# A change to a kernel

A Trainium2 kernel in raw Bass. Each change is traced through the code before it is run; then its result is given, and at the end why.

## The inputs

From the reference program:

~~~python
kernel_name = 'mk_gnn_preln_d4_gnn_r32_8cab4d'
~~~

The reference program's inputs, by name, type and shape:

~~~text
x: float32 [3125, 32]
src: int32 [100000]
dst: int32 [100000]
edge_attr_16: float32 [100000, 16]
edge_attr_3: float32 [100000, 3]
edge_attr_4: float32 [100000, 4]
edge_attr_5: float32 [100000, 5]
edge_weight1: float32 [100000, 1]
node_vec: float32 [3125]
L0_gnn_W_edge: float32 [32, 32]
L0_gnn_b_edge: float32 [32]
L0_gnn_W_att: float32 [1, 512]
L0_gnn_b_att: float32 [1]
L0_gnn_W_lar: float32 [1, 8]
L0_gnn_b_lar: float32 [1]
L1_gnn_W: float32 [6, 8, 8]
L2_gnn_W_enc1: float32 [32, 64]
L2_gnn_b_enc1: float32 [64]
L2_gnn_W_hid: float32 [6, 64, 64]
L2_gnn_b_hid: float32 [6, 64]
L2_gnn_W_dec2: float32 [64, 32]
L2_gnn_b_dec2: float32 [32]
L2_gnn_W_dec3: float32 [32, 32]
L2_gnn_b_dec3: float32 [32]
L2_gnn_bn_gamma_hid: float32 [4, 64]
L2_gnn_bn_beta_hid: float32 [4, 64]
L2_gnn_bn_gamma_out: float32 [2, 32]
L2_gnn_bn_beta_out: float32 [2, 32]
L2_gnn_Wres_enc1: float32 [32, 64]
L2_gnn_bres_enc1: float32 [64]
L2_gnn_Wres_dec2: float32 [64, 32]
L2_gnn_bres_dec2: float32 [32]
L3_gnn_Wf1: float32 [80, 64]
L3_gnn_bf1: float32 [64]
L3_gnn_Wf2: float32 [64, 64]
L3_gnn_bf2: float32 [64]
L3_gnn_Wn1: float32 [64, 64]
L3_gnn_bn1: float32 [64]
L3_gnn_Wn2: float32 [64, 32]
L3_gnn_bn2: float32 [32]
~~~

## The kernel

This version passes the check below. Parts that the changes do not touch are left out, as marked.

~~~python
from contextlib import ExitStack, contextmanager
import concourse.bass as bass
import numpy as np
from concourse import mybir
F32 = mybir.dt.float32
F16 = mybir.dt.float16
I32 = mybir.dt.int32
U32 = mybir.dt.uint32
ALU = mybir.AluOpType
ACT = mybir.ActivationFunctionType
X = mybir.AxisListType.X
ds = bass.ds
P = 128
N = 3125
NB = -(-N // P)
NP = NB * P
E = 100000
J = 4
TS = J * P
T = -(-E // TS)
EC = T * J
D = 32
K8 = 8
HALF = NP // 2
BIG = 1.0e30
# ... lines 26 to 31 stand in the diff
GC = 8
GN = EC // GC // 2
JP = 2 * J
PS = JP * P
PN = T // 2
SL = 2
assert PN % SL == 0 and T % QT == 0 and EC % (2 * GC) == 0 and T % 2 == 0
PHASES = 6
class Tools:
    def __init__(self, nc, ctx, stage):
        self.nc, self.ctx, self.stage, self.sems = nc, ctx, stage, []
    def sb(self, name, shape, dt=F32):
        return self.ctx.enter_context(self.nc.sbuf_tensor(f"{self.stage}_{name}", shape, dt))
    def ps(self, name, shape, dt=F32):
        return self.ctx.enter_context(self.nc.psum_tensor(f"{self.stage}_{name}", shape, dt))
    def sem(self, name):
        self.sems.append(self.ctx.enter_context(self.nc.semaphore(f"{self.stage}_{name}")))
        return self.sems[-1]
# ... lines 50 to 59 left out
class Chain:
    def __init__(self, eng, sem):
        self.eng, self.sem, self.n = eng, sem, 0
# ... lines 63 to 67 left out
def bcast(ap, shape):
    return ap.broadcast_to(shape)
def setup(nc, g, a, dr):
    with stage_tools(nc, "setup") as t:
# ... lines 72 to 83 left out
        ids = g.ids
# ... lines 85 to 235 left out
def edge_logits(nc, g, a, dr):
    with stage_tools(nc, "logit") as t:
        s_load, s_w = t.sem("loaded"), t.sem("weights")
        s_p1, s_sq1, s_r1 = t.sem("spread"), t.sem("squared1"), t.sem("bases1")
        s_z2, s_sq2, s_r2 = t.sem("features"), t.sem("squared2"), t.sem("bases2")
        s_wr, s_wd, s_at, s_ev = t.sem("half_weighed"), t.sem("weighed"), t.sem("summed"), t.sem("copied")
# ... lines 242 to 252 left out
        with nc.Block() as block:
# ... lines 254 to 296 left out
            def _(e):
# ... lines 298 to 304 left out
                def step(i, par, last=False):
                    for q in range(QT):
# ... lines 307 to 309 left out
                        for h in range(2):
                            e.activation(r2[:, s, h, :], z2[s][:, h, :], ACT.Square, bias=bias2[:, h:h + 1],
                                         scale=1.0 / DENOM).then_inc(s_sq2, 1)
# ... lines 313 to 322 left out
            def _(e):
                e.wait_ge(s_w, 7)
                e.sem_inc(s_at, 2)
                def expand(i):
                    e.matmul(p1[:, :], spread[:, :], ea[:, ds(i * TS, TS)], start=True, stop=True).then_inc(s_p1, 1)
# ... lines 328 to 332 left out
                def weigh(n, par, q):
                    e.wait_ge(s_wd, n + 3)
                    e.matmul(pa[par][:, :], pick[:, q, :], wd[:, q % 2, :], start=(q == 0), stop=(q == QT - 1)).then_inc(s_at, 1)
                def step(i, par, last=False):
                    for q in range(QT):
# ... lines 338 to 342 left out
                        if q == 0 and not last:
                            e.wait_ge(s_sq1, i + 1)
                            expand(i + 1)
                        if q == 0:
                            e.wait_ge(s_ev, i + 1)
                        if q > 0:
                            weigh(n - 1, par, q - 1)
                    weigh(i * QT + QT - 1, par, QT - 1)
                expand(0)
                with e.Fori(0, QN // 2, 1) as k:
# ... lines 353 to 359 stand in the diff
        e.wait_ge(s_slot[h][1], k + 1)
        e.sem_inc(s_claim, 1)
        e.tensor_copy(idx[:, h, :], g.src_i[:, ds(c * GC, GC)]).then_inc(s_idx, 1)
        e.wait_ge(s_idx, c + 1)
        e.sem_inc(s_claim, 1)
        for j in range(GC):
            e.indirect_dma_start(slots[:, h, j, :], None, table,
                                 bass.IndirectOffsetOnAxis(ap=idx[:, h, j:j + 1].bitcast(U32), axis=0)).then_inc(s_slot[h][0], 16)
    def keep(c, k, h):
        e.wait_ge(s_slot[h][0], 16 * GC * (k + 1))
        e.sem_inc(s_claim, 1)
        e.tensor_copy(everything[:, ds(c * GC, GC), :], slots[:, h, :, 0:width]).then_inc(s_kept, 2)
        e.wait_ge(s_kept, 2 * (c + 1))
        e.sem_inc(s_slot[h][1], 1)
    e.sem_inc(s_slot[0][1], 1)
# ... lines 375 to 380 stand in the diff
        keep(2 * i - 1, i - 1, 1)
        fetch(2 * i + 1, i, 1)
    keep(2 * GN - 2, GN - 1, 0)
    keep(2 * GN - 1, GN - 1, 1)
def tile_range(e, g, b):
    return (e.value_load(g.bounds[0:1, ds(b, 1)], min_val=0, max_val=T - 1),
            e.value_load(g.bounds[0:1, ds(b + NB, 1)], min_val=0, max_val=T))
class Count:
    def __init__(self, e, name, most):
        self.e, self.most = e, most
        self.reg = e.alloc_register(name)
        e.reg_mov(self.reg, 0)
    def now(self):
# ... lines 394 to 399 stand in the diff
    with stage_tools(nc, "count") as t:
        s_slot = [(g.rows_landed[0][h], t.sem(f"free{h}")) for h in range(2)]
        s_claim, s_kept = t.sem("claim"), t.sem("kept")
        s_oh, s_used, s_sum, s_ev, s_out, s_st = (t.sem(n) for n in (
            "onehot", "used", "summed", "copied", "landed", "stored"))
        s_z, s_turn = t.sem("zeros"), t.sem("turn")
        slots = t.sb("slots", [P, 2, GC, AW])
        ohs = t.sb("ohs", [P, J, NP], F16)
        ohd = t.sb("ohd", [P, J, P], F16)
        zero = t.sb("zero", [1, 512], F16)
        row = t.sb("row", [P, 2, NP], F16)
        degc = t.sb("degc", [P, NB, CB])
        acc = t.ps("acc", [P, CB, 512])
        with nc.Block() as block:
# ... lines 414 to 417 left out
            def _(e):
                e.memset(zero[:, :], 0.0).then_inc(s_z, 1)
                v = Count(e, "v", VISITS)
                with e.Fori(0, NB, 1) as b:
                    lo, hi = tile_range(e, g, b)
                    with e.Fori(lo, hi, 1) as tt:
                        n = v.now()
                        for j in range(J):
                            e.wait_ge(s_used, n * J + j + 1)
                            e.tensor_scalar(ohd[:, j, :], g.ids16[:, ds(b * P, P)], g.dst_c[:, ds(tt * J + j, 1)], None, ALU.is_equal).then_inc(s_oh, 1)
# ... lines 428 to 430 left out
            def _(e):
# ... lines 432 to 434 left out
                with e.Fori(0, NB, 1) as b:
                    lo, hi = tile_range(e, g, b)
# ... lines 437 to 452 left out
                    e.matmul(acc[:, CB - 1, 0:P], zero[0:1, 0:P], zero[0:1, 0:P], start=False, stop=True,
                             skip_group_check=True).then_inc(s_sum, 1)
# ... lines 455 to 478 left out
def pair_range(e, g, b):
    lo, hi = tile_range(e, g, b)
    return e.snap(lo // 2, min_val=0, max_val=T // 2 - 1), e.snap((hi + 1) // 2, min_val=0, max_val=T // 2)
def raw_logits(nc, g, a, dr, G, raw):
    bf = mybir.dt.bfloat16
# ... lines 484 to 520 left out
def block_range(e, g, pair, turn):
    e.sem_inc(turn, 1)
    both = e.value_load(g.pair_blocks[0:1, ds(pair, 1)], min_val=0, max_val=32 * NB + NB - 1)
    return e.snap(both % 32, min_val=0, max_val=NB - 1), e.snap(both // 32, min_val=0, max_val=NB)
# ... lines 525 to 530 left out
def maxima(nc, g, dr, best):
    with stage_tools(nc, "amax") as t:
        s_in = [t.sem(f"inputs{s}") for s in range(SL)]
        s_free = [t.sem(f"free{s}") for s in range(SL)]
        s_z, s_v, s_turn = t.sem("start"), t.sem("steps"), t.sem("turn")
        raw_b, dstb = t.sb("raw_b", [P, SL, PS]), t.sb("dstb", [P, SL, PS], F16)
        pen, dump, top = t.sb("pen", [P, 2, PS], mybir.dt.bfloat16), t.sb("dump", [P, PS]), t.sb("top", [P, 1])
        with nc.Block() as block:
            @block.sync
            def _(e):
                for s in range(SL):
                    e.sem_inc(s_free[s], 1)
                def step(i, s, last):
                    tt = i * SL + s
                    e.wait_ge(s_free[s], i + 1)
                    e.dma_start(raw_b[:, s, :], dr["raw"][ds(tt, 1), :].partition_broadcast(P)).then_inc(s_in[s], 16)
                    e.dma_start(dstb[:, s, :], dr["dst16"][ds(tt, 1), :].partition_broadcast(P)).then_inc(s_in[s], 16)
                pairs(e, step)
            @block.vector
            def _(e):
                e.memset(best[:, :], -0.1 * BIG).then_inc(s_z, 1)
                e.memset(top[:, :], -BIG).then_inc(s_z, 1)
                e.wait_ge(s_z, 2)
                v = Count(e, "amax_v", VISITS)
                def step(i, s, last):
                    lo, hi = block_range(e, g, i * SL + s, s_turn)
                    e.wait_ge(s_in[s], i * 32 + 32)
                    e.sem_inc(s_turn, 1)
                    with e.Fori(lo, hi, 1) as b:
                        n = v.now()
                        e.tensor_scalar(pen[:, s % 2, :], dstb[:, s, :], g.node_c[:, ds(b, 1)], -BIG,
                                        ALU.not_equal, ALU.mult).then_inc(s_v, 1)
                        e.wait_ge(s_v, n * 3 + 1)
                        e.sem_inc(s_turn, 1)
                        e.tensor_tensor_reduce(dump[:, :], raw_b[:, s, :], pen[:, s % 2, :], 1.0, -BIG,
                                               ALU.add, ALU.max, top[:, :]).then_inc(s_v, 1)
                        e.wait_ge(s_v, n * 3 + 2)
                        e.tensor_tensor(best[:, ds(b, 1)], best[:, ds(b, 1)], top[:, :], ALU.max).then_inc(s_v, 1)
                        e.wait_ge(s_v, n * 3 + 3)
                        e.sem_inc(s_turn, 1)
                        v.up()
                    e.sem_inc(s_free[s], 1)
# ... lines 573 to 593 stand in the diff
                for s in range(SL):
                    e.sem_inc(s_free[s], 1)
                def step(i, s, last):
                    e.wait_ge(s_free[s], i + 1)
                    e.dma_start(dstb[:, s, :], dr["dst16"][ds(i * SL + s, 1), :].partition_broadcast(P)).then_inc(s_in[s], 16)
                pairs(e, step)
            @block.vector
            def _(e):
                e.memset(zero[:, :], 0.0).then_inc(s_z, 1)
                c = Chain(e, s_p)
                c(e.tensor_copy(part[:, :, 0], best[:, :]))
                c(e.tensor_tensor(rest[:, :], best[:, :], part[:, :, 0], ALU.subtract))
                c(e.tensor_copy(part[:, :, 1], rest[:, :]))
# ... lines 607 to 707 stand in the diff
def scatter(nc, g, dr, G, sums, harmonics=None, table=None):
    width = H9 * D if harmonics is not None else D + 1
    with stage_tools(nc, "scatter1" if harmonics is not None else "scatter0") as t:
        s_oh = [t.sem(f"onehot{s}") for s in range(2)]
        s_used = [t.sem(f"used{s}") for s in range(2)]
        s_z, s_sum, s_ev, s_load, s_turn = (t.sem(n) for n in (
            "zeros", "summed", "copied", "loaded", "turn"))
        s_slot = [(g.rows_landed[1][h], t.sem(f"free{h}")) for h in range(2)]
        s_claim, s_kept = t.sem("claim"), t.sem("kept")
        oh = t.sb("oh", [P, 2, J, P])
        zero = t.sb("zero", [1, 512], F16)
        if harmonics is not None:
            prod = t.sb("prod", [P, 2, J, H9, D])
            sh = t.sb("sh", [P, EC, H9])
            slots = t.sb("slots", [P, 2, GC, D])
        acc = t.ps("acc", [P, 512])
        with nc.Block() as block:
            if harmonics is not None:
                @block.sync
                def _(e):
# ... lines 728 to 740 stand in the diff
                        n = v.now()
                        for s in range(2):
                            e.wait_ge(s_used[s], n + 1)
                            for j in range(J):
                                m = e.tensor_scalar(oh[:, s, j, :], g.ids[:, ds(b * P, P)], g.dst_c[:, ds((u * 2 + s) * J + j, 1)], None,
                                                    ALU.is_equal)
                                if harmonics is None and j == J - 1:
                                    m.then_inc(s_oh[s], 1)
                            if harmonics is not None:
                                if s == 0:
                                    e.wait_ge(s_kept, u * 2 + 2)
                                c0 = (u * 2 + s) * J
                                e.tensor_tensor(prod[:, s, :, :, :],
                                                bcast(G[:, ds(c0, J), :].unsqueeze(2), [P, J, H9, D]),
# ... lines 755 to 760 stand in the diff
                e.sem_inc(s_used[0], 1)
                e.sem_inc(s_used[1], 1)
                v = Count(e, f"{t.stage}_pe", VISITS)
                with e.Fori(0, NB, 1) as b:
                    lo, hi = pair_range(e, g, b)
                    e.wait_ge(s_ev, b + 1)
                    e.matmul(acc[:, 0:width], zero[0:1, 0:P], zero[0:1, 0:width], start=True, stop=False, skip_group_check=True)
                    with e.Fori(lo, hi, 1) as u:
                        n = v.now()
                        for s in range(2):
                            e.wait_ge(s_oh[s], n + 1)
                            for j in range(J):
                                if harmonics is not None:
                                    rows = prod[:, s, j, :, :].rearrange("p c f -> p (c f)")
                                else:
                                    rows = G[:, ds((u * 2 + s) * J + j, 1), :].rearrange("p a f -> p (a f)")
                                m = e.matmul(acc[:, 0:width], oh[:, s, j, :], rows, start=False, stop=False, skip_group_check=True)
                            m.then_inc(s_used[s], 1)
                        v.up()
                    e.matmul(acc[:, 0:1], zero[0:1, 0:P], zero[0:1, 0:1], start=False, stop=True,
# ... lines 781 to 790 stand in the diff
        m, v, sq = t.sb("mean", [P, NB]), t.sb("var", [P, NB]), t.sb("sq", [P, NB, D])
        den, mix = t.sb("den", [P, NB]), t.sb("mix", [P, NB, D])
        with nc.Block() as block:
            root = [0, 0]
            @block.vector
            def _(e):
                c = Chain(e, s_v)
                if sums is not None:
                    c(e.tensor_scalar(den[:, :], sums[:, :, D], 1e-8, None, ALU.add))
                    c(e.reciprocal(den[:, :], den[:, :]))
# ... lines 801 to 812 left out
            def _(e):
                if table is not None:
                    e.wait_ge(s_v, root[1])
                    e.dma_start(table.rearrange("(b p) f -> p b f", p=P), g.h[:, :, :]).then_inc(s_out, 16)
                    e.wait_ge(s_out, 16)
def mix_products(nc, g, a, sums, mixed):
    with stage_tools(nc, "mix") as t:
        s_load, s_w, s_pe, s_a, s_out, s_v = (t.sem(n) for n in ("loaded", "weights", "turned", "copied", "mixed", "kept"))
# ... lines 821 to 824 left out
        with nc.Block() as block:
# ... lines 826 to 837 left out
            def _(e):
                for b in range(NB):
# ... lines 840 to 842 left out
                    e.activation(turned[:, b % 2, :, :].rearrange("p q n -> p (q n)"), pt[b % 2][:, :], ACT.Copy).then_inc(s_a, 1)
            @block.tensor
            def _(e):
                e.wait_ge(s_w, 1)
# ... lines 847 to 853 left out
                for b in range(NB):
                    if b >= 2:
                        e.wait_ge(s_a, b - 1)
                    for q in range(3):
                        m = e.transpose(pt[b % 2][:, q * P:(q + 1) * P], sums[:, b, q * BW:(q + 1) * BW], g.ident[:, :])
                    m.then_inc(s_pe, 1)
                    if b:
# ... lines 861 to 867 stand in the diff
    SG = [(s, min(8, NB - s)) for s in range(0, NB, 8)]
    with stage_tools(nc, "turn") as t:
        s_ld = [t.sem(f"loaded{i}") for i in range(2)]
        s_t, s_ea, s_ev, s_one, s_deg, s_id = (t.sem(n) for n in ("turned", "copied_a", "copied_v", "ones", "degree", "diagonal"))
        row = t.sb("row", [P, 2, NP], F16)
        one = t.sb("one", [P, 1], F16)
        pt = [t.ps(f"pt{i}", [P, 8, P], F16) for i in range(4)]
        pd = t.ps("pd", [P, NB])
        zero = t.sb("zero", [1, P], F16)
        with nc.Block() as block:
# ... lines 878 to 884 left out
            def _(e):
                e.wait_ge(s_one, 2)
                e.matmul(pd[:, :], zero[0:1, :], zero[0:1, 0:NB], start=True, stop=False, skip_group_check=True)
                for b in range(NB):
                    e.wait_ge(s_ld[b % 2], 16 * (b // 2 + 1))
                    for k, (s0, n) in enumerate(SG):
                        if b:
                            e.wait_ge(s_ea if k % 2 else s_ev, 2 * b if k >= 2 else 2 * b - 1)
# ... lines 893 to 929 left out
def gcn(nc, g, stage, CT, z, fin, weights, outs):
    fo = sum(w.shape[1] for w in weights)
    with stage_tools(nc, stage) as t:
        s_v, s_a, s_w, s_agg, s_ev, s_y, s_yv, s_b = (t.sem(n) for n in (
            "vector", "scalar", "weights", "aggregated", "copied", "mixed", "used", "bias"))
        zs = t.sb("zs", [P, NB, fin])
        parts = t.sb("parts", [P, NB, 2 * fin], F16)
# ... lines 937 to 940 left out
        py = [t.ps(f"py{i}", [P, 4, fo]) for i in range(2)]
# ... lines 942 to 1019 left out
        part, part2 = t.sb("part", [P, w]), t.sb("part2", [P, w])
# ... lines 1021 to 1023 left out
        pm, pv = t.ps("pm", [P, w]), t.ps("pv", [P, w])
# ... lines 1025 to 1067 left out
        py = [t.ps(f"py{i}", [P, fo]) for i in range(2)]
# ... lines 1069 to 1105 left out
def residual_gcn(nc, g, a, dr):
    with stage_tools(nc, "l2") as t:
# ... lines 1108 to 1124 left out
        linear(nc, g, "dec2_res", Mv, HID, a["Wres_dec2"], a["bres_dec2"], B[:, :, 0:D])
        gcn(nc, g, "dec2", CT, Mv, HID, [a["W_dec2"]], [(a["b_dec2"], A[:, :, 0:D], False)])
        batchnorm(nc, g, "dec2_bn", A[:, :, 0:D], D, a["gamma_out"][0], a["beta_out"][0], B[:, :, 0:D], B[:, :, 0:D])
        gcn(nc, g, "dec3", CT, B[:, :, 0:D], D, [a["W_dec3"]], [(a["b_dec3"], A[:, :, 0:D], False)])
        batchnorm(nc, g, "dec3_bn", A[:, :, 0:D], D, a["gamma_out"][1], a["beta_out"][1], A[:, :, HID - D:], B[:, :, 0:D])
        next_layer(nc, g, a, "layer3", dr["table1"], mixed=A[:, :, HID - D:])
ED = 16
FH = 2 * HID
def edge_flows(nc, g, a, dr, sums):
    bf = mybir.dt.bfloat16
# ... lines 1135 to 1142 stand in the diff
        idx = t.sb("idx", [P, SL, JP], I32)
# ... lines 1144 to 1150 stand in the diff
        SB = -(-NB * HID // 512)
        acc = t.ps("acc", [P, SB * 512])
        with nc.Block() as block:
            @block.gpsimd
            def _(e):
                def step(i, s, last):
                    e.wait_ge(s_pre[s], i + 1)
                    e.sem_inc(s_claim, 1)
                    e.tensor_copy(idx[:, s, :], g.src_i[:, ds((i * SL + s) * JP, JP)]).then_inc(s_idx, 1)
                    e.wait_ge(s_idx, i * SL + s + 1)
                    e.sem_inc(s_claim, 1)
# ... lines 1162 to 1167 left out
            def _(e):
                e.wait_ge(s_z, 3)
                e.dma_start(W[0:ED, :], a["Wf1_edge"]).then_inc(s_ld, 16)
                def load(tt, s):
                    e.dma_start(dstb[:, s, :], dr["dst16"][ds(tt, 1), :].partition_broadcast(P)).then_inc(s_in[s], 16)
                    e.dma_start(xin[0:ED, s, :, :], a["edge_attr_16"][ds(tt, 1), :, :, :]
                                .rearrange("a k j p -> (a k) j p")).then_inc(s_in[s], 16)
                def store(tt, s):
                    e.wait_ge(s_lo, tt + 3)
# ... lines 1177 to 1189 left out
                for s in range(SL):
                    store(PN - SL + s, s)
                    stored(PN - SL + s)
            @block.vector
            def _(e):
                e.memset(zero[:, :], 0.0).then_inc(s_z, 1)
                e.memset(xin[:, :, :, :], 0.0).then_inc(s_z, 1)
                e.memset(W[:, :], 0.0).then_inc(s_z, 1)
# ... lines 1198 to 1213 stand in the diff
                        masks(*((i, s + 1) if s < SL - 1 else (i + 1, 0)))
                    e.wait_ge(s_ph, tt + 1)
# ... lines 1216 to 1230 stand in the diff
                masks(0, 0)
                pairs(e, step)
            @block.scalar
            def _(e):
                e.sem_inc(s_act, 6)
                def step(i, s, last):
                    tt = i * SL + s
                    e.wait_ge(s_stf, tt + 1)
                    e.wait_ge(s_lo, tt + 1)
                    e.wait_ge(s_hfree, tt + 1)
                    e.wait_ge(s_pre[s], i + 2)
                    e.activation(hl[:, s % 2, :, 0:HID], pre[:, s % 2, :, HID:], ACT.Relu).then_inc(s_act, 1)
                    e.activation(r2[:, s % 2, :, :], pre[:, s % 2, :, HID:], ACT.Relu, scale=LOW).then_inc(s_act, 1)
                    e.activation(hid[:, s % 2, :, :], pre[:, s % 2, :, 0:HID], ACT.Relu).then_inc(s_act, 1)
                pairs(e, step)
                e.wait_ge(s_sum, 1)
                e.activation(sums[:, :, :], acc[:, 0:NB * HID].rearrange("p (b f) -> p b f", f=HID), ACT.Copy).then_inc(s_ev, 1)
                e.wait_ge(s_ev, 1)
            @block.tensor
# ... lines 1250 to 1262 stand in the diff
                    for k in range(2):
                        e.matmul(ph[s % 2][:, k * J:(k + 1) * J, :], zero[0:1, 0:P], zero[0:1, :], start=True, stop=False,
# ... lines 1265 to 1281 stand in the diff
                    tt = i * SL + s
# ... lines 1283 to 1298 stand in the diff
                e.matmul(acc[:, 0:1], zero[0:1, 0:P], zero[0:1, 0:1], start=False, stop=True,
                         skip_group_check=True).then_inc(s_sum, 1)
def backward_sums(nc, g, a, dr, back):
    with stage_tools(nc, "back") as t:
        s_ld = [t.sem(f"loaded{i}") for i in range(SL)]
        s_free = [t.sem(f"free{i}") for i in range(SL)]
        s_oh, s_used, s_z, s_sum, s_ev = (t.sem(n) for n in ("onehot", "used", "zeros", "summed", "copied"))
        hl = t.sb("hl", [P, SL, JP * FH], F16)
        ohs = t.sb("ohs", [P, J, NP], F16)
        zero = t.sb("zero", [1, 512], F16)
        acc = t.ps("acc", [P, CB, 512])
        with nc.Block() as block:
            @block.sync
            def _(e):
                def step(i, s, last):
                    e.wait_ge(s_free[s], i + 1)
                    e.dma_start(hl[:, s, :], dr["hidden"][ds(i * SL + s, 1), :, :].rearrange("a p n -> (a p) n")).then_inc(s_ld[s], 16)
                pairs(e, step)
            @block.vector
            def _(e):
                e.memset(zero[:, :], 0.0).then_inc(s_z, 1)
                def step(i, s, last):
                    for j in range(JP):
                        c = (i * SL + s) * JP + j
                        e.wait_ge(s_used, c + 1)
                        e.tensor_scalar(ohs[:, j % J, 0:N + 1], g.ids16[:, 0:N + 1], g.src_f[:, ds(c, 1)], None,
                                        ALU.is_equal).then_inc(s_oh, 1)
# ... lines 1326 to 1328 left out
            def _(e):
# ... lines 1330 to 1347 left out
                e.matmul(acc[:, CB - 1, 0:1], zero[0:1, 0:P], zero[0:1, 0:1], start=False, stop=True,
                         skip_group_check=True).then_inc(s_sum, 1)
# ... lines 1350 to 1355 left out
def node_flows(nc, g, a, fwd, back, res):
    with stage_tools(nc, "node_flow") as t:
        s_ld, s_t, s_a, s_y, s_v, s_w = (t.sem(n) for n in ("loaded", "turned", "copied", "mixed", "vector", "weights"))
# ... lines 1359 to 1362 left out
        py = [t.ps(f"py{i}", [P, HID]) for i in range(2)]
# ... lines 1364 to 1410 left out
    bf = mybir.dt.bfloat16
    with stage_tools(nc, "l3") as t:
        s_ld, s_v, s_ids, s_st = t.sem("loaded"), t.sem("vector"), t.sem("ids"), t.sem("stored")
        g.src_i, g.dst_c, g.src_f = t.sb("src_i", [P, EC], I32), t.sb("dst_c", [P, EC]), t.sb("src_f", [P, EC])
        g.ids, g.ids16, g.pd3 = t.sb("ids", [P, NP]), t.sb("ids16", [P, NP], F16), t.sb("pd3", [P, NB, 3, FH], bf)
        sums, res = t.sb("sums", [P, NB, HID]), t.sb("res", [P, NB, HID])
# ... lines 1417 to 1486 left out
    for idx, (le, ln, lo) in enumerate(combos):
# ... lines 1488 to 1518 left out
        g.node_c = t.sb("node_c", [P, NB])
# ... lines 1520 to 1527 left out
        g.src_i, g.dst_c, g.src_f = te.sb("src_i", [P, EC], I32), te.sb("dst_c", [P, EC]), te.sb("src_f", [P, EC])
        g.ids = te.sb("ids", [P, NP])
# ... lines 1530 to 1549 left out
                sums = t1.sb("sums", [P, NB, H9 * D])
                mixed = t1.sb("mixed", [P, NB, D])
                G = t1.sb("G", [P, EC, D])
# ... lines 1553 to 1570 left out
    def rows(v, n, fill=0):
# ... lines 1572 to 1626 left out
~~~

## The check

Each version is built for the chip and then run in the instruction-level simulator with its race detector on. The run must end, and the outputs must be finite and agree with the reference within bounds. A version can fail by a data race, a semaphore race, a deadlock, NaN or inf, wrong values, a read of memory that it has not written, or a refusal by the build. The simulator fills memory that was never written with NaN and refuses most reads of bytes that still belong to an earlier tile. The race detector takes semaphore waits and drains, with what follows from them, as order. Queue order serves between TensorE's matmuls and transposes, except in the row-tile case below; on another engine it does not order a compute instruction's write after an earlier compute instruction's read, whatever the distance. It also counts as data races, when nothing orders them, two engines on one PSUM bank and 32-partition quadrant, reads included; two matmuls from different row tiles of one tiling mode into one bank and quadrant; and two Pool instructions in which different Q7 cores both read or both write the same 16 partitions, the cores being counted from each operand's start partition. A wait on an engine's compute instruction covers its earlier compute instructions. Most reads of SBUF or PSUM bytes last written under another tensor's name are refused, padding included.

## Change 1, to the kernel above

~~~diff
--- before.py
+++ after.py
@@ -26,6 +26,7 @@
 EPS = 1e-5
 GRID = np.linspace(-2.0, 2.0, K8, dtype=np.float32)
 DENOM = float(GRID[1] - GRID[0])
+LOW = 4096.0
 QT = 4
 QN = T // QT
 AW = 36
@@ -353,7 +354,7 @@
                     step(2 * k, 0)
                     step(2 * k + 1, 1)
                 step(QN - 1, 0, True)
-def node_gather(e, t, g, table, width, slots, everything, s_slot, s_claim, s_kept):
+def node_gather(e, t, g, table, width, slots, everything, s_slot, s_claim, s_kept, keeper=None):
     idx = t.sb("idx", [P, 2, GC], I32)
     s_idx = t.sem("idx")
     def fetch(c, k, h):
@@ -375,6 +376,11 @@
     e.sem_inc(s_slot[1][1], 1)
     fetch(0, 0, 0)
     fetch(1, 0, 1)
+    if keeper is not None:
+        with e.Fori(1, GN, 1) as i:
+            fetch(2 * i, i, 0)
+            fetch(2 * i + 1, i, 1)
+        return
     with e.Fori(1, GN, 1) as i:
         keep(2 * i - 2, i - 1, 0)
         fetch(2 * i, i, 0)
@@ -394,6 +400,22 @@
         return self.e.snap(self.reg, min_val=0, max_val=self.most)
     def up(self):
         self.e.reg_add(self.reg, self.reg, 1)
+def keep_rows(e, width, slots, everything, s_slot, s_kept):
+    with e.Fori(0, GN, 1) as i:
+        for h in range(2):
+            e.wait_ge(s_slot[h][0], 16 * GC * (i + 1))
+            e.activation(everything[:, ds((2 * i + h) * GC, GC), :], slots[:, h, :, 0:width], ACT.Copy).then_inc(s_kept, 2)
+            e.wait_ge(s_kept, 2 * (2 * i + h + 1))
+            e.sem_inc(s_slot[h][1], 1)
+class Range:
+    def __init__(self, e, name):
+        self.e, self.lo, self.hi = e, e.alloc_register(f"{name}_lo"), e.alloc_register(f"{name}_hi")
+    def load(self, g, pair, turn):
+        lo, hi = block_range(self.e, g, pair, turn)
+        self.e.reg_mov(self.lo, lo)
+        self.e.reg_mov(self.hi, hi)
+    def blocks(self):
+        return self.e.Fori(self.e.snap(self.lo, min_val=0, max_val=NB - 1), self.e.snap(self.hi, min_val=0, max_val=NB), 1)
 VISITS = NB * T
 CB = -(-NP // 512)
 def count_and_gather(nc, g, a, dr, G):
@@ -573,21 +595,23 @@
                 pairs(e, step)
 def weighted_sums(nc, g, dr, raw, G, best, sums):
     bf = mybir.dt.bfloat16
-    SB = -(-NB * HID // 512)
+    SB = -(-NB * 2 * D // 512)
     with stage_tools(nc, "weigh") as t:
-        s_in = [t.sem(f"inputs{s}") for s in range(SL)]
-        s_free = [t.sem(f"free{s}") for s in range(SL)]
-        s_z, s_p, s_mask, s_mused, s_pm, s_w, s_wf, s_exp, s_oh, s_oused, s_sum, s_ev, s_turn = (t.sem(n) for n in (
-            "zeros", "parts", "mask", "mask_used", "picked", "difference", "steps", "weights", "onehot", "onehot_used",
+        s_in, s_free, s_mask, s_mused, s_oh, s_oused = ([t.sem(f"{n}{s}") for s in range(SL)] for n in (
+            "inputs", "free", "mask", "mask_used", "onehot", "onehot_used"))
+        s_z, s_p, s_pm, s_w, s_wf, s_exp, s_wg, s_hi, s_lo, s_rfree, s_sum, s_ev, s_turn = (t.sem(n) for n in (
+            "zeros", "parts", "picked", "difference", "steps", "weights", "weighed", "high", "low", "rows_used",
             "summed", "copied", "turn"))
         zero, part, rest = t.sb("zero", [1, 512], bf), t.sb("part", [P, NB, 3], bf), t.sb("rest", [P, NB])
-        dstb, mask = t.sb("dstb", [P, SL, PS], F16), t.sb("mask", [P, JP, P], bf)
-        me, w = t.sb("me", [P, 2, JP]), t.sb("w", [P, SL, JP])
-        oh = t.sb("oh", [P, JP, P])
-        pm = [t.ps(f"pm{i}", [P, JP, 4]) for i in range(2)]
-        acc = t.ps("acc", [P, SB * 512])
-        def after(i, s, n):
-            return (i, s + n) if s + n < SL else (i + 1, s + n - SL)
+        dstb, mask = t.sb("dstb", [P, SL, PS], F16), t.sb("mask", [P, SL, JP, P], bf)
+        me, w = t.sb("me", [P, SL, JP]), t.sb("w", [P, SL, JP])
+        wg, scaled = t.sb("wg", [P, JP, D + 1]), t.sb("scaled", [P, JP, D + 1])
+        rows = t.sb("rows", [P, SL, JP, 2, D + 1], F16)
+        oh = t.sb("oh", [P, SL, JP, P], F16)
+        high = t.sb("high", [P, NB, 2 * D])
+        den = t.sb("den", [P, NB, 2])
+        pm = [t.ps(f"pm{i}", [P, JP, 4]) for i in range(SL)]
+        acc, acd = t.ps("acc", [P, SB * 512]), t.ps("acd", [P, NB, 2])
         with nc.Block() as block:
             @block.sync
             def _(e):
@@ -607,101 +631,125 @@
                 c(e.tensor_tensor(rest[:, :], rest[:, :], part[:, :, 1], ALU.subtract))
                 c(e.tensor_copy(part[:, :, 2], rest[:, :]))
                 e.sem_inc(s_wf, 4)
-                vm, vo = Count(e, "weigh_masks", VISITS), Count(e, "weigh_onehots", VISITS)
+                e.sem_inc(s_lo, 1)
+                vm, vo = ([Count(e, f"weigh_{n}{s}", VISITS) for s in range(SL)] for n in ("masks", "onehots"))
+                own = [Range(e, f"weigh_v{s}") for s in range(SL)]
                 def masks(i, s):
-                    lo, hi = block_range(e, g, i * SL + s, s_turn)
+                    own[s].load(g, i * SL + s, s_turn)
                     e.wait_ge(s_in[s], i * 16 + 16)
                     e.sem_inc(s_turn, 1)
-                    with e.Fori(lo, hi, 1) as b:
-                        n = vm.now()
-                        e.wait_ge(s_mused, n + 1)
-                        e.tensor_scalar(mask[:, :, :], dstb[:, s, :].rearrange("p (j n) -> p j n", j=JP), g.node_c[:, ds(b, 1)],
-                                        None, ALU.is_equal).then_inc(s_mask, 1)
-                        vm.up()
-                    e.wait_ge(s_mask, vm.now())
+                    with own[s].blocks() as b:
+                        n = vm[s].now()
+                        e.wait_ge(s_mused[s], n + 1)
+                        e.tensor_scalar(mask[:, s, :, :], dstb[:, s, :].rearrange("p (j n) -> p j n", j=JP), g.node_c[:, ds(b, 1)],
+                                        None, ALU.is_equal).then_inc(s_mask[s], 1)
+                        vm[s].up()
+                    e.wait_ge(s_mask[s], vm[s].now())
                     e.sem_inc(s_free[s], 1)
                 def difference(i, s):
                     tt = i * SL + s
                     e.wait_ge(s_pm, tt + 1)
-                    e.tensor_reduce(me[:, s % 2, :], pm[s % 2][:, :, 0:3], X, ALU.add).then_inc(s_wf, 1)
+                    e.tensor_reduce(me[:, s, :], pm[s][:, :, 0:3], X, ALU.add).then_inc(s_wf, 1)
                     e.wait_ge(s_wf, tt * 2 + 5)
-                    e.tensor_tensor(w[:, s, :], raw[:, ds(tt * JP, JP)], me[:, s % 2, :], ALU.subtract).then_inc(s_wf, 1)
+                    e.tensor_tensor(w[:, s, :], raw[:, ds(tt * JP, JP)], me[:, s, :], ALU.subtract).then_inc(s_wf, 1)
                     e.wait_ge(s_wf, tt * 2 + 6)
                     e.tensor_scalar(w[:, s, :], w[:, s, :], 0.0, None, ALU.min).then_inc(s_w, 1)
                 def step(i, s, last):
                     tt = i * SL + s
+                    e.wait_ge(s_exp, tt + 1)
+                    e.tensor_tensor(wg[:, :, :], G[:, ds(tt * JP, JP), :], bcast(w[:, s, :].unsqueeze(2), [P, JP, D + 1]),
+                                    ALU.mult).then_inc(s_wg, 1)
+                    with own[s].blocks() as b:
+                        n = vo[s].now()
+                        e.wait_ge(s_oused[s], n + 1)
+                        for j in range(JP):
+                            m = e.tensor_scalar(oh[:, s, j, :], g.ids16[:, ds(b * P, P)], g.dst_c[:, ds(tt * JP + j, 1)],
+                                                None, ALU.is_equal)
+                        m.then_inc(s_oh[s], 1)
+                        vo[s].up()
+                    e.wait_ge(s_hi, tt * 2 + 2)
+                    e.scalar_tensor_tensor(rows[:, s, :, 1, :], rows[:, s, :, 0, :], -LOW, scaled[:, :, :],
+                                           ALU.mult, ALU.add).then_inc(s_lo, 1)
                     if not last:
-                        masks(*after(i, s, 2))
-                    if not last or s < SL - 1:
-                        difference(*after(i, s, 1))
-                    lo, hi = block_range(e, g, tt, s_turn)
-                    e.wait_ge(s_exp, tt + 1)
-                    e.sem_inc(s_turn, 1)
-                    with e.Fori(lo, hi, 1) as b:
-                        n = vo.now()
-                        e.wait_ge(s_oused, n + 1)
-                        for j in range(JP):
-                            m = e.tensor_scalar(oh[:, j, :], g.ids[:, ds(b * P, P)], g.dst_c[:, ds(tt * JP + j, 1)],
-                                                w[:, s, j:j + 1], ALU.is_equal, ALU.mult)
-                        m.then_inc(s_oh, 1)
-                        vo.up()
+                        masks(i + 1, s)
+                    if not last or s == 0:
+                        difference(*((i, 1) if s == 0 else (i + 1, 0)))
                 masks(0, 0)
                 masks(0, 1)
                 difference(0, 0)
                 pairs(e, step)
+                e.wait_ge(s_ev, 2)
+                e.scalar_tensor_tensor(sums[:, :, 0:D], high[:, :, D:], 1.0 / LOW, high[:, :, 0:D], ALU.mult, ALU.add).then_inc(s_p, 1)
+                e.scalar_tensor_tensor(sums[:, :, D], den[:, :, 1], 1.0 / LOW, den[:, :, 0], ALU.mult, ALU.add).then_inc(s_p, 1)
+                e.wait_ge(s_p, 7)
             @block.scalar
             def _(e):
+                def exp(tt, s):
+                    e.wait_ge(s_w, tt + 1)
+                    e.activation(w[:, s, :], w[:, s, :], ACT.Exp).then_inc(s_exp, 1)
                 def step(i, s, last):
-                    e.wait_ge(s_w, i * SL + s + 1)
-                    e.activation(w[:, s, :], w[:, s, :], ACT.Exp).then_inc(s_exp, 1)
+                    tt = i * SL + s
+                    e.wait_ge(s_wg, tt + 1)
+                    e.wait_ge(s_rfree, tt + 1)
+                    e.wait_ge(s_lo, tt + 1)
+                    e.activation(rows[:, s, :, 0, :], wg[:, :, :], ACT.Copy).then_inc(s_hi, 1)
+                    e.activation(scaled[:, :, :], wg[:, :, :], ACT.Copy, scale=LOW).then_inc(s_hi, 1)
+                    if not last or s == 0:
+                        exp(tt + 1, 1 - s)
+                exp(0, 0)
                 pairs(e, step)
                 e.wait_ge(s_sum, 1)
-                e.activation(sums[:, :, :], acc[:, 0:NB * HID].rearrange("p (b f) -> p b f", f=HID)[:, :, 0:D + 1],
-                             ACT.Copy).then_inc(s_ev, 1)
-                e.wait_ge(s_ev, 1)
+                e.activation(high[:, :, :], acc[:, 0:NB * 2 * D].rearrange("p (b f) -> p b f", f=2 * D), ACT.Copy).then_inc(s_ev, 1)
+                e.activation(den[:, :, :], acd[:, :, :], ACT.Copy).then_inc(s_ev, 1)
             @block.tensor
             def _(e):
                 e.wait_ge(s_z, 1)
                 e.wait_ge(s_p, 5)
-                e.sem_inc(s_mused, 1)
-                e.sem_inc(s_oused, 1)
+                for s in range(SL):
+                    e.sem_inc(s_mused[s], 1)
+                    e.sem_inc(s_oused[s], 1)
+                e.sem_inc(s_rfree, 2)
                 for k in range(SB):
                     e.matmul(acc[:, 512 * k:512 * k + 512], zero[0:1, 0:P], zero[0:1, :], start=True, stop=False,
                              skip_group_check=True)
-                vm, vo = Count(e, "weigh_picks", VISITS), Count(e, "weigh_sums", VISITS)
+                e.matmul(acd[:, :, :], zero[0:1, 0:P], zero[0:1, 0:2 * NB], start=True, stop=False, skip_group_check=True)
+                vm, vo = ([Count(e, f"weigh_{n}{s}", VISITS) for s in range(SL)] for n in ("picks", "sums"))
+                own = [Range(e, f"weigh_pe{s}") for s in range(SL)]
                 def picks(i, s):
-                    tt = i * SL + s
-                    lo, hi = block_range(e, g, tt, s_turn)
-                    e.wait_ge(s_wf, tt * 2 + 2)
-                    e.matmul(pm[s % 2][:, :, :], zero[0:1, 0:P], zero[0:1, 0:4 * JP], start=True, stop=False, skip_group_check=True)
-                    with e.Fori(lo, hi, 1) as b:
-                        n = vm.now()
-                        e.wait_ge(s_mask, n + 1)
+                    own[s].load(g, i * SL + s, s_turn)
+                    e.wait_ge(s_wf, (i * SL + s) * 2 + 2)
+                    e.matmul(pm[s][:, :, :], zero[0:1, 0:P], zero[0:1, 0:4 * JP], start=True, stop=False, skip_group_check=True)
+                    with own[s].blocks() as b:
+                        n = vm[s].now()
+                        e.wait_ge(s_mask[s], n + 1)
                         for j in range(JP):
-                            m = e.matmul(pm[s % 2][:, j, 0:3], mask[:, j, :], part[:, ds(b, 1), :].rearrange("p a k -> p (a k)"),
+                            m = e.matmul(pm[s][:, j, 0:3], mask[:, s, j, :], part[:, ds(b, 1), :].rearrange("p a k -> p (a k)"),
                                          start=False, stop=False, skip_group_check=True)
-                        m.then_inc(s_mused, 1)
-                        vm.up()
-                    e.matmul(pm[s % 2][:, 0, 3:4], zero[0:1, 0:P], zero[0:1, 0:1], start=False, stop=True,
+                        m.then_inc(s_mused[s], 1)
+                        vm[s].up()
+                    e.matmul(pm[s][:, 0, 3:4], zero[0:1, 0:P], zero[0:1, 0:1], start=False, stop=True,
                              skip_group_check=True).then_inc(s_pm, 1)
                 def step(i, s, last):
-                    tt = i * SL + s
+                    e.wait_ge(s_lo, i * SL + s + 2)
+                    with own[s].blocks() as b:
+                        n = vo[s].now()
+                        e.wait_ge(s_oh[s], n + 1)
+                        for j in range(JP):
+                            e.matmul(acc[:, ds(b * (2 * D), 2 * D)], oh[:, s, j, :], rows[:, s, j, :, 0:D], start=False,
+                                     stop=False, skip_group_check=True)
+                            m = e.matmul(acd[:, ds(b, 1), :].rearrange("p a k -> p (a k)"), oh[:, s, j, :], rows[:, s, j, :, D],
+                                         start=False, stop=False, skip_group_check=True)
+                        m.then_inc(s_oused[s], 1)
+                        vo[s].up()
+                    e.wait_ge(s_oused[s], vo[s].now() + 1)
+                    e.sem_inc(s_rfree, 1)
                     if not last:
-                        picks(*after(i, s, 2))
-                    lo, hi = block_range(e, g, tt, s_turn)
-                    with e.Fori(lo, hi, 1) as b:
-                        n = vo.now()
-                        e.wait_ge(s_oh, n + 1)
-                        for j in range(JP):
-                            m = e.matmul(acc[:, ds(b * HID, D + 1)], oh[:, j, :],
-                                         G[:, ds(tt * JP + j, 1), :].rearrange("p a f -> p (a f)"), start=False, stop=False,
-                                         skip_group_check=True)
-                        m.then_inc(s_oused, 1)
-                        vo.up()
+                        picks(i + 1, s)
                 picks(0, 0)
                 picks(0, 1)
                 pairs(e, step)
-                e.matmul(acc[:, 0:1], zero[0:1, 0:P], zero[0:1, 0:1], start=False, stop=True,
+                e.matmul(acc[:, 0:1], zero[0:1, 0:P], zero[0:1, 0:1], start=False, stop=True, skip_group_check=True)
+                e.matmul(acd[:, 0, 0:1], zero[0:1, 0:P], zero[0:1, 0:1], start=False, stop=True,
                          skip_group_check=True).then_inc(s_sum, 1)
 H9 = 9
 BW = 96
@@ -728,13 +776,14 @@
                     e.dma_start(sh[:, :, :], harmonics).then_inc(s_load, 16)
                 @block.gpsimd
                 def _(e):
-                    node_gather(e, t, g, table, D, slots, G, s_slot, s_claim, s_kept)
+                    node_gather(e, t, g, table, D, slots, G, s_slot, s_claim, s_kept, keeper="scalar")
             @block.vector
             def _(e):
                 e.memset(zero[:, :], 0.0).then_inc(s_z, 1)
                 if harmonics is not None:
                     e.wait_ge(s_load, 16)
                 v = Count(e, f"{t.stage}_v", VISITS)
+                e.sem_inc(s_ev, 1)
                 with e.Fori(0, NB, 1) as b:
                     lo, hi = pair_range(e, g, b)
                     with e.Fori(lo, hi, 1) as u:
@@ -755,6 +804,8 @@
                                                 bcast(sh[:, ds(c0, J), :].unsqueeze(3), [P, J, H9, D]),
                                                 ALU.mult).then_inc(s_oh[s], 1)
                         v.up()
+                    e.wait_ge(s_sum, b + 1)
+                    e.tensor_copy(sums[:, ds(b, 1), :].rearrange("p a f -> p (a f)"), acc[:, 0:width]).then_inc(s_ev, 1)
             @block.tensor
             def _(e):
                 e.wait_ge(s_z, 1)
@@ -781,10 +832,7 @@
                              skip_group_check=True).then_inc(s_sum, 1)
             @block.scalar
             def _(e):
-                e.sem_inc(s_ev, 1)
-                with e.Fori(0, NB, 1) as b:
-                    e.wait_ge(s_sum, b + 1)
-                    e.activation(sums[:, ds(b, 1), :].rearrange("p a f -> p (a f)"), acc[:, 0:width], ACT.Copy).then_inc(s_ev, 1)
+                keep_rows(e, D, slots, G, s_slot, s_kept)
 def next_layer(nc, g, a, stage, table, sums=None, mixed=None):
     with stage_tools(nc, stage) as t:
         s_v, s_a, s_out = t.sem("vector"), t.sem("scalar"), t.sem("stored")
@@ -861,7 +909,6 @@
                         mix(b - 1)
                 mix(NB - 1)
 HID = 64
-LOW = 4096.0
 DC = [min(512, N - c) for c in range(0, N, 512)]
 TAIL = N - (NB - 1) * P
 def turn_counts(nc, g, dr, CT):
@@ -1135,8 +1182,9 @@
     with stage_tools(nc, "flow") as t:
         s_in = [t.sem(f"inputs{s}") for s in range(SL)]
         s_pre = [t.sem(f"added{s}") for s in range(SL)]
-        s_ph, s_mask, s_mused, s_oh, s_oused, s_act, s_lo = (t.sem(n) for n in (
-            "parts", "mask", "mask_used", "onehot", "onehot_used", "relu", "low"))
+        s_mask, s_mused, s_oh, s_oused = ([t.sem(f"{n}{s}") for s in range(SL)] for n in (
+            "mask", "mask_used", "onehot", "onehot_used"))
+        s_ph, s_act, s_lo = (t.sem(n) for n in ("parts", "relu", "low"))
         s_hfree, s_st, s_stf, s_idx, s_claim, s_z, s_sum, s_ev, s_ld = (t.sem(n) for n in (
             "hidden_used", "stored", "place", "idx", "claim", "zeros", "summed", "copied", "weights"))
         s_turn = t.sem("turn")
@@ -1144,7 +1192,7 @@
         rows = t.sb("rows", [P, SL, JP, FH])
         dstb, xin = t.sb("dstb", [P, SL, PS], F16), t.sb("xin", [P, SL, JP, P])
         W, zero = t.sb("W", [P, FH]), t.sb("zero", [1, 512], bf)
-        mask, oh = t.sb("mask", [P, JP, P], bf), t.sb("oh", [P, JP, P])
+        mask, oh = t.sb("mask", [P, SL, JP, P], bf), t.sb("oh", [P, SL, JP, P])
         pre, hid, r2 = t.sb("pre", [P, 2, JP, FH]), t.sb("hid", [P, 2, JP, HID]), t.sb("r2", [P, 2, JP, HID])
         hl = t.sb("hl", [P, 2, JP, FH], F16)
         ph = [t.ps(f"ph{i}", [P, JP, FH]) for i in range(2)]
@@ -1198,16 +1246,17 @@
                 for s in range(SL):
                     e.sem_inc(s_pre[s], 1)
                 e.sem_inc(s_lo, 2)
-                vm, vo = Count(e, "flow_masks", VISITS), Count(e, "flow_onehots", VISITS)
+                vm, vo = ([Count(e, f"flow_{n}{s}", VISITS) for s in range(SL)] for n in ("masks", "onehots"))
+                own = [Range(e, f"flow_v{s}") for s in range(SL)]
                 def masks(i, s):
                     e.wait_ge(s_in[s], i * 32 + 32)
-                    lo, hi = block_range(e, g, i * SL + s, s_turn)
-                    with e.Fori(lo, hi, 1) as b:
-                        n = vm.now()
-                        e.wait_ge(s_mused, n + 1)
-                        e.tensor_scalar(mask[:, :, :], dstb[:, s, :].rearrange("p (j n) -> p j n", j=JP), g.node_c[:, ds(b, 1)],
-                                        None, ALU.is_equal).then_inc(s_mask, 1)
-                        vm.up()
+                    own[s].load(g, i * SL + s, s_turn)
+                    with own[s].blocks() as b:
+                        n = vm[s].now()
+                        e.wait_ge(s_mused[s], n + 1)
+                        e.tensor_scalar(mask[:, s, :, :], dstb[:, s, :].rearrange("p (j n) -> p j n", j=JP), g.node_c[:, ds(b, 1)],
+                                        None, ALU.is_equal).then_inc(s_mask[s], 1)
+                        vm[s].up()
                 def step(i, s, last):
                     tt = i * SL + s
                     if not last or s < SL - 1:
@@ -1216,15 +1265,14 @@
                     e.wait_ge(g.rows_landed[2][s], 16 * JP * (i + 1))
                     e.wait_ge(s_act, tt * 3 + 3)
                     e.tensor_tensor(pre[:, s % 2, :, :], ph[s % 2][:, :, :], rows[:, s, :, :], ALU.add).then_inc(s_pre[s], 1)
-                    lo, hi = block_range(e, g, tt, s_turn)
-                    with e.Fori(lo, hi, 1) as b:
-                        n = vo.now()
-                        e.wait_ge(s_oused, n + 1)
+                    with own[s].blocks() as b:
+                        n = vo[s].now()
+                        e.wait_ge(s_oused[s], n + 1)
                         for j in range(JP):
-                            m = e.tensor_scalar(oh[:, j, :], g.ids[:, ds(b * P, P)], g.dst_c[:, ds(tt * JP + j, 1)],
+                            m = e.tensor_scalar(oh[:, s, j, :], g.ids[:, ds(b * P, P)], g.dst_c[:, ds(tt * JP + j, 1)],
                                                 None, ALU.is_equal)
-                        m.then_inc(s_oh, 1)
-                        vo.up()
+                        m.then_inc(s_oh[s], 1)
+                        vo[s].up()
                     e.wait_ge(s_act, tt * 3 + 9)
                     e.scalar_tensor_tensor(hl[:, s % 2, :, HID:], hl[:, s % 2, :, 0:HID], -LOW, r2[:, s % 2, :, :],
                                            ALU.mult, ALU.add).then_inc(s_lo, 1)
@@ -1250,13 +1298,15 @@
             def _(e):
                 e.wait_ge(s_z, 3)
                 e.wait_ge(s_ld, 16)
-                e.sem_inc(s_mused, 1)
-                e.sem_inc(s_oused, 1)
+                for s in range(SL):
+                    e.sem_inc(s_mused[s], 1)
+                    e.sem_inc(s_oused[s], 1)
                 e.sem_inc(s_hfree, 2)
                 for k in range(SB):
                     e.matmul(acc[:, 512 * k:512 * k + 512], zero[0:1, 0:P], zero[0:1, :], start=True, stop=False,
                              skip_group_check=True)
-                vm, vo = Count(e, "flow_picks", VISITS), Count(e, "flow_sums", VISITS)
+                vm, vo = ([Count(e, f"flow_{n}{s}", VISITS) for s in range(SL)] for n in ("picks", "sums"))
+                own = [Range(e, f"flow_pe{s}") for s in range(SL)]
                 def parts(i, s):
                     e.wait_ge(s_in[s], i * 32 + 32)
                     e.wait_ge(s_pre[s], i + 1)
@@ -1265,17 +1315,17 @@
                                  skip_group_check=True)
                     for j in range(JP):
                         e.matmul(ph[s % 2][:, j, :], xin[:, s, j, :], W[:, :], start=False, stop=False, skip_group_check=True)
-                    lo, hi = block_range(e, g, i * SL + s, s_turn)
-                    with e.Fori(lo, hi, 1) as b:
-                        n = vm.now()
-                        e.wait_ge(s_mask, n + 1)
+                    own[s].load(g, i * SL + s, s_turn)
+                    with own[s].blocks() as b:
+                        n = vm[s].now()
+                        e.wait_ge(s_mask[s], n + 1)
                         for j in range(JP):
                             for k in range(3):
-                                m = e.matmul(ph[s % 2][:, j, :], mask[:, j, :],
+                                m = e.matmul(ph[s % 2][:, j, :], mask[:, s, j, :],
                                              g.pd3[:, ds(b, 1), k, :].rearrange("p a f -> p (a f)"),
                                              start=False, stop=False, skip_group_check=True)
-                        m.then_inc(s_mused, 1)
-                        vm.up()
+                        m.then_inc(s_mused[s], 1)
+                        vm[s].up()
                     e.matmul(ph[s % 2][:, JP - 1, 0:1], zero[0:1, 0:P], zero[0:1, 0:1], start=False, stop=True,
                              skip_group_check=True).then_inc(s_ph, 1)
                 def step(i, s, last):
@@ -1283,16 +1333,15 @@
                     if not last or s < SL - 1:
                         parts(*((i, s + 1) if s < SL - 1 else (i + 1, 0)))
                     e.wait_ge(s_act, tt * 3 + 9)
-                    lo, hi = block_range(e, g, tt, s_turn)
-                    with e.Fori(lo, hi, 1) as b:
-                        n = vo.now()
-                        e.wait_ge(s_oh, n + 1)
+                    with own[s].blocks() as b:
+                        n = vo[s].now()
+                        e.wait_ge(s_oh[s], n + 1)
                         for j in range(JP):
-                            m = e.matmul(acc[:, ds(b * HID, HID)], oh[:, j, :], hid[:, s % 2, j, :], start=False, stop=False,
+                            m = e.matmul(acc[:, ds(b * HID, HID)], oh[:, s, j, :], hid[:, s % 2, j, :], start=False, stop=False,
                                          skip_group_check=True)
-                        m.then_inc(s_oused, 1)
-                        vo.up()
-                    e.wait_ge(s_oused, vo.now() + 1)
+                        m.then_inc(s_oused[s], 1)
+                        vo[s].up()
+                    e.wait_ge(s_oused[s], vo[s].now() + 1)
                     e.sem_inc(s_hfree, 1)
                 parts(0, 0)
                 pairs(e, step)
~~~

### Trace

1. The hunks, in order.
 - `LOW` moves to the top of the file.
 - `node_gather` gains `keeper`. With it, Pool only fetches.
 - `keep_rows` is new and runs on ScalarE. `Range` is new and holds block bounds in registers.
 - `weighted_sums`: semaphores and the `mask` and `oh` buffers become per slot; `rows` is new and per slot. `wg`, `scaled`, `high`, `den` and the PSUM tensor `acd` are new. `rows` and `oh` are F16, and the sums are split into a high and a low part.
 - `scatter`: Pool fetches, ScalarE keeps, VectorE evacuates `acc`.
 - `edge_flows`: masks, one-hots and their semaphores become per slot, with `Range` for the bounds.

2. `node_gather` with a keeper. Numbers: T = 196, EC = 784, GN = 49. Pool adds 1 to each free semaphore, and `fetch(0,0,0)` waits for 1. ScalarE waits for `16 * GC * (i + 1)` = 128, copies, waits for `s_kept` 2, then increments free to 2. `fetch(2,1,0)` waits for 2. The last trip, i = 48, waits for 6272, and 49 fetches per half give exactly that. Could refilled `idx` race with the DMAs that read it? The free wait follows the full landing of those DMAs, so that is ordered.

3. `s_kept` seen from VectorE in `scatter`. Pair u needs columns 8u to 8u+7, which are chunk u. The wait `u * 2 + 2` equals the value after chunk u. For u = 97 it is 196 = 2·98, so the counts meet.

4. Evacuation by VectorE. At b = 0 the `s_ev` value 1 lets TensorE zero `acc`. VectorE feeds the one-hots, waits for `s_sum` 1, copies, and `s_ev` becomes 2. TensorE waits for 2 at b = 1. Each bank access lies on one side of a semaphore, and no cycle appears. `keep_rows` uses `slots`, which exists only with harmonics. The calls of `scatter` are left out, so nothing is concluded about a call without them.

5. PSUM in `weighted_sums`. SB = ceil(25·64/512) = 4 banks, plus two `pm` banks and one for `acd`: 7 of 8. Each slice of `acc` starts at a multiple of 64 elements, so none crosses a bank. The F16 operands `oh` and `rows` agree in dtype. `high` and `den` are written whole by ScalarE before VectorE reads them after `s_ev` 2. The SBUF growth is about 13 KB, and the full total cannot be formed from the printed lines.

6. Start-up of `weighted_sums`. `s_wf` starts at 4, `s_lo` at 1, `s_rfree` at 2, and each `s_mused` and `s_oused` at 1.
 - `picks(0, 0)` waits for `s_wf` 2 and `picks(0, 1)` for 4, both met at once. The masks alternate with the picks on `s_mask[s]` and `s_mused[s]`.
 - `difference(0, 0)` takes `s_pm` 1 and moves `s_wf` to 5 and then 6, and `s_w` to 1. ScalarE's `exp(0, 0)` gives `s_exp` 1.
 - The preamble completes, since here both sides run their block loops at the same time.

7. `step` at tt = 0 with one block. VectorE writes `wg` (`s_wg` 1). In the loop n = 0 it waits for `s_oused[0]` ≥ 1, builds eight one-hots, and `s_oh[0]` becomes 1. ScalarE needs `s_wg` 1, `s_rfree` 1 and `s_lo` 1, so `s_hi` reaches 2. VectorE then writes the low half of `rows`, and `s_lo` becomes 2. TensorE waits `e.wait_ge(s_lo, i * SL + s + 2)` = 2, then runs its visit, and `s_oused[0]` becomes 2. One block works.

8. Is `wg` safe from overwriting at tt = 1? VectorE waits for `s_exp` 2. That `exp` follows both ScalarE copies of `wg`, and a wait on an engine's compute instruction covers its earlier compute instructions. The same reasoning covers `scaled`: ScalarE waits for `s_lo` tt+1 before it rewrites it.

9. What if a pair covers two blocks? Take such a pair in slot s, with m earlier visits in that slot.
 - VectorE, first visit: waits for `s_oused[s]` ≥ m+1, which is met, and increments `s_oh[s]`.
 - VectorE, second visit: `n = m+1`, so `e.wait_ge(s_oused[s], n + 1)` asks for m+2. Beyond the initial 1, only `m.then_inc(s_oused[s], 1)` on TensorE adds to it, so TensorE must have finished this pair's first visit.
 - TensorE, before its first visit of this pair: waits for `s_lo` ≥ tt+2.
 - `s_lo` stands at 1 + tt. Its next increment is on the `scalar_tensor_tensor` into `rows[:, s, :, 1, :]`, which VectorE issues after the whole one-hot loop.
 VectorE waits for TensorE and TensorE waits for VectorE. No other engine increments `s_lo` or `s_oused`.

10. Do such pairs occur? A pair holds 1024 of 100352 padded edge places, so there are 98 pairs. A node has 32 edges on average, so a block of 128 nodes has about 4096 on average, near four pairs. With edges in destination order, a block border falls inside a pair almost every time, giving about 24 two-block pairs. The padding is only 352 places, so the blocks cannot be aligned to pairs. In an unsorted order a pair would likely cover still more blocks. The code keeps a general `lo, hi` range per pair for this. The cycle would be met around the fourth or fifth pair.

11. Does the older form have the same cycle? There TensorE waited only for `s_oh` before each visit, so the two loops alternated. The `s_lo` wait ahead of the TensorE loop is new here.

12. `edge_flows`, by comparison. TensorE waits for `s_act` tt·3+9 before its loop. That needs ScalarE's activations of tt, which wait for `s_pre[s]` (incremented before the one-hot loop) and `s_lo` tt+1 (initial 2). The low half is not needed by TensorE's loop, so two-block pairs pass there.

13. Several waits now stand directly before a `Fori` without the earlier `sem_inc`. The printed lines do not show that this matters.

14. Weighing. Gather, keeping, evacuation and flow close on their semaphores. In `weighted_sums`, a pair with two blocks is forecast to stop for ever between `s_oused[s]` on VectorE and `s_lo` on TensorE, on every schedule. No earlier race or refusal was found, so the forecast is a deadlock.

Verdict before the run: it deadlocks (chance of passing: 4 in 100).

### Result

The version deadlocked.

~~~text
DeadlockException: Deadlock detected!
simulate(): machine quiescent with 6 timeline(s) still parked — deadlock:
  Core 0: DVE waits for PE, PE waits for DVE.
  The program has branches, so an instruction said to be still to come may never run.
  Core 0: DVE is stuck at I-12933 (FusedRegOps, just before kernel.py:666): weigh_onehot_used1 (Sem166) is 10 and must be >= 11. PE I-2712 (Matmult, kernel.py:740) adds 1 on each pass of its loop, and PE is stuck in that loop at I-12986; 1 more instruction would add to it.
  Core 0: PE is stuck at I-12986 (FusedRegOps, just after kernel.py:730): weigh_low (Sem175) is 20 and must be >= 21. DVE I-2065 (TensorScalarPtr, kernel.py:671) adds 1 on each pass of its loop, and DVE is stuck in that loop at I-12933; 3 more instructions would add to it.
  Core 0: SP is stuck at I-12894 (FusedRegOps, just before kernel.py:622): weigh_free1 (Sem158) is 11 and must be >= 12. DVE I-2278 (EventSemaphore, just before kernel.py:652) adds 1 on each pass of its loop, and DVE is stuck in that loop at I-12933.
  Core 0: ACT is stuck at I-2409 (Activation, kernel.py:689): weigh_difference (Sem170) is 20 and must be >= 21. DVE I-2141 (TensorScalarPtr, kernel.py:656) adds 1 on each pass of its loop, and DVE is stuck in that loop at I-12933; 2 more instructions would add to it.
  Core 0: PL is stuck at I-2903 (EventSemaphore): barrier_Pool_Activation_PE_DVE_SP_gather (Sem96) is 0 and must be >= 4. PE I-2896 (Drain, just after kernel.py:752) would add 1, but comes 102 instructions after I-12986, where PE is stuck; 263 more instructions would add to it.
~~~

## Trying a fix

Step 9 found it. At pair 19, slot 1, nine visits preceded it, so VectorE's second visit wants `weigh_onehot_used1` 11 over 10, while TensorE wants `weigh_low` 21 over 20. The low half must precede the one-hot loop; nothing in it uses a one-hot.

~~~diff
--- before.py
+++ after.py
@@ -660,4 +660,7 @@
                     e.tensor_tensor(wg[:, :, :], G[:, ds(tt * JP, JP), :], bcast(w[:, s, :].unsqueeze(2), [P, JP, D + 1]),
                                     ALU.mult).then_inc(s_wg, 1)
+                    e.wait_ge(s_hi, tt * 2 + 2)
+                    e.scalar_tensor_tensor(rows[:, s, :, 1, :], rows[:, s, :, 0, :], -LOW, scaled[:, :, :],
+                                           ALU.mult, ALU.add).then_inc(s_lo, 1)
                     with own[s].blocks() as b:
                         n = vo[s].now()
@@ -668,7 +671,4 @@
                         m.then_inc(s_oh[s], 1)
                         vo[s].up()
-                    e.wait_ge(s_hi, tt * 2 + 2)
-                    e.scalar_tensor_tensor(rows[:, s, :, 1, :], rows[:, s, :, 0, :], -LOW, scaled[:, :, :],
-                                           ALU.mult, ALU.add).then_inc(s_lo, 1)
                     if not last:
                         masks(i + 1, s)
~~~

With `s_lo` at tt + 2 before the loop, both engines alternate per block. The earlier `s_hi` wait needs `s_rfree` tt + 1, hence TensorE's step tt - 2 only, whose one-hots are already issued. The same wait orders the low write after old readers of that `rows` slot. Counts and space stay unchanged. Remaining risk is a fault past pair 19, in the final sums or in `scatter` and `edge_flows`, or a value bound missed by the F16 split. Chance of passing: 86 in 100.

The patched version passed the check.

The run confirms that both block loops now pass pairs with more than one block and that the check finds no second fault; it was not run on a chip. It proves no other hunk alone. The patch cures the fault. It gives up the overlap of ScalarE's two copies of `wg` with the same pair's one-hot loop; the per-slot buffers stay. `edge_flows` needs no such move, since its TensorE loop waits for `s_act`, not `s_lo`.

## Why change 1 failed

A wait before a consumer's loop must not need an increment that, for the same pair or block, stands after a producer's loop which the consumer's loop feeds, unless the credits that the producer already holds cover every trip of its loop. The rule comes from the code. Before the change TensorE used G itself as the moving operand and had no `s_lo` wait, so its loop alternated with VectorE's on `s_oh` and `s_oused`. A chip would hang too (not run). The Trainium skill's page "Debugging Trainium Hangs" names unsatisfiable semaphore waits as a usual cause.

The trace in hindsight. The forecast was right, by the right cause; step 9 decided it.

Step 10 is false in "The cycle would be met around the fourth or fifth pair". It was met at tt = 19, the twentieth pair; an earlier pair with two blocks would have stopped the run sooner.

Step 10's "about 24 two-block pairs" rests on a guess about edge order, since the lines that fill `pair_blocks` are left out. The failing run confirms only that one pair with at least two blocks exists. It also speaks against "near four pairs" to a block over the first pairs: with blocks of that size, and borders inside pairs, about four borders would have fallen inside the first nineteen pairs, yet each of those passed with at most one visit. Nor does "so the blocks cannot be aligned to pairs" follow from the small padding: a block of exactly 4096 edges fills four pairs of 1024 with no padding.

The doubt in step 13 is settled for this check: the patched version keeps those waits directly before a `Fori` and passed.

To carry over. To check it: when a wait is added in front of a consumer's loop, check whether its increment comes after a producer's loop that needs credits from that same consumer loop, and trace a pass with more trips than the producer has initial credits (here two), since one trip can run on the initial credit alone.
